# Re-staggered software pipeline of the memory-augmented attention phase (`attention1`): score prefetch, score copies, diagonal exclusion and top-32 search

A Trainium2 kernel in raw Bass, reviewed for correctness before it was run.

## The reference

~~~python
import numpy as np
import jax
import jax.numpy as jnp
def _softmax(x, axis=-1):
    return jax.nn.softmax(x, axis=axis)
def _gelu(x):
    return jax.nn.gelu(x, approximate=True)
def _silu(x):
    return jax.nn.silu(x)
def _sigmoid(x):
    return jax.nn.sigmoid(x)
def _layernorm(x, axis=-1, eps=1e-05):
    m = jnp.mean(x, axis=axis, keepdims=True)
    v = jnp.var(x, axis=axis, keepdims=True)
    return (x - m) / jnp.sqrt(v + eps)
def _scatter_add(tgt, idx, src, axis=0):
    return tgt.at[idx].add(src)
def _segment_sum(src, seg, n):
    return jax.ops.segment_sum(src, seg, n)
kernel_name = 'mk_lm_tower_d2_tok_ids256_r4_13b78b'
def setup_inputs(seed: int=0):
    np.random.seed(seed)
    _w = jnp.asarray
    def _rec_inputs():
        import jax
        import jax.numpy as jnp
        _rk = jax.random.key(seed)
        x = jax.random.randint(jax.random.fold_in(_rk, 1), (16, 512), 0, 4360, jnp.int32)
        return x
    x = _rec_inputs()
    def _L0_tok_setup():
        import jax, jax.numpy as jnp
        import numpy as np
        VOCAB = 4360
        PROJ = 64
        PAD_IDX = 0
        key = jax.random.key(seed)
        k1, k2 = jax.random.split(key)
        x = jax.random.randint(k1, (64, 512), 0, VOCAB, dtype=jnp.int64)
        W = jax.random.normal(k2, (PROJ, VOCAB), dtype=jnp.float32) * 0.02
        return {'x': x, 'W': W}
    _L0_tok_all = _L0_tok_setup()
    _L0_tok_in = {k: v for k, v in _L0_tok_all.items() if k in ('W',)}
    del _L0_tok_all
    def _L0_attn_setup():
        import jax, jax.numpy as jnp
        import numpy as np
        import math
        DIM = 64
        key = jax.random.key(seed)
        kx, kq, kk, kv = jax.random.split(key, 4)
        B, N, D = (2, 2048, DIM)
        x = jax.random.normal(kx, (B, N, D), dtype=jnp.float32)
        s = 1.0 / math.sqrt(D)
        Wq = jax.random.uniform(kq, (D, D), dtype=jnp.float32, minval=-s, maxval=s)
        Wk = jax.random.uniform(kk, (D, D), dtype=jnp.float32, minval=-s, maxval=s)
        Wv = jax.random.uniform(kv, (D, D), dtype=jnp.float32, minval=-s, maxval=s)
        return {'x': x, 'Wq': Wq, 'Wk': Wk, 'Wv': Wv}
    _L0_attn_all = _L0_attn_setup()
    _L0_attn_in = {k: v for k, v in _L0_attn_all.items() if k in ('Wq', 'Wk', 'Wv')}
    del _L0_attn_all
    def _L0_ffn_setup():
        import math
        import jax, jax.numpy as jnp
        import numpy as np
        CAPACITY_FACTOR = 1.25
        TOP_K = 2
        LN_EPS = 1e-05
        def _layer_norm(x, gamma, beta):
            mu = jnp.mean(x, axis=-1, keepdims=True)
            var = jnp.var(x, axis=-1, keepdims=True)
            return (x - mu) * jax.lax.rsqrt(var + LN_EPS) * gamma + beta
        key = jax.random.key(seed)
        ks = jax.random.split(key, 4)
        B, S, D, F, E = (8, 1024, 64, 128, 8)
        x = jax.random.normal(ks[0], (B, S, D), dtype=jnp.float32)
        Wr = jax.random.normal(ks[1], (D, E), dtype=jnp.float32) / np.sqrt(D)
        br = jnp.zeros((E,), jnp.float32)
        W1 = jax.random.normal(ks[2], (E, D, F), dtype=jnp.float32) / np.sqrt(D)
        b1 = jnp.zeros((E, F), jnp.float32)
        W2 = jax.random.normal(ks[3], (E, F, D), dtype=jnp.float32) / np.sqrt(F)
        b2 = jnp.zeros((E, D), jnp.float32)
        gamma = jnp.ones((D,), jnp.float32)
        beta = jnp.zeros((D,), jnp.float32)
        return {'x': x, 'Wr': Wr, 'br': br, 'W1': W1, 'b1': b1, 'W2': W2, 'b2': b2, 'gamma': gamma, 'beta': beta}
    _L0_ffn_all = _L0_ffn_setup()
    _L0_ffn_in = {k: v for k, v in _L0_ffn_all.items() if k in ('Wr', 'br', 'W1', 'b1', 'W2', 'b2', 'gamma', 'beta')}
    del _L0_ffn_all
    def _L1_attn_setup():
        import jax, jax.numpy as jnp
        import numpy as np
        B, N, DIM = (4, 512, 64)
        H, HD, M = (8, 32, 4)
        SPARSE_TOPK = 32
        key = jax.random.key(seed)
        ks = jax.random.split(key, 6)
        x = jax.random.normal(ks[0], (B, N, DIM), dtype=jnp.float32)
        w_qkv = jax.random.normal(ks[1], (DIM, 3 * H * HD), dtype=jnp.float32) * 0.02
        b_qkv = jnp.zeros((3 * H * HD,), dtype=jnp.float32)
        w_proj = jax.random.normal(ks[2], (H * HD, DIM), dtype=jnp.float32) * 0.02
        b_proj = jnp.zeros((DIM,), dtype=jnp.float32)
        scale = jnp.ones((1, H, 1, 1), dtype=jnp.float32)
        mem_k = jax.random.normal(ks[3], (H, M, HD), dtype=jnp.float32)
        mem_v = jax.random.normal(ks[4], (H, M, HD), dtype=jnp.float32)
        return {'x': x, 'w_qkv': w_qkv, 'b_qkv': b_qkv, 'w_proj': w_proj, 'b_proj': b_proj, 'scale': scale, 'mem_k': mem_k, 'mem_v': mem_v}
    _L1_attn_all = _L1_attn_setup()
    _L1_attn_in = {k: v for k, v in _L1_attn_all.items() if k in ('w_qkv', 'b_qkv', 'w_proj', 'b_proj', 'scale', 'mem_k', 'mem_v')}
    del _L1_attn_all
    def _L1_ffn_setup():
        import jax, jax.numpy as jnp
        import numpy as np
        B, T, IN_DIM = (64, 64, 64)
        HID, OUT_DIM = (128, 64)
        N_LAYERS, N_EXPERTS, N_SHARED = (2, 16, 1)
        key = jax.random.key(seed)
        ks = jax.random.split(key, 10)
        s = 0.02
        x = jax.random.normal(ks[0], (B, T, IN_DIM), dtype=jnp.float32)
        route_id = jax.random.randint(ks[1], (B,), 0, N_EXPERTS)
        Wi = jax.random.normal(ks[2], (HID, IN_DIM), dtype=jnp.float32) * s
        bi = jnp.zeros((HID,), dtype=jnp.float32)
        Wr = jax.random.normal(ks[3], (N_LAYERS, N_EXPERTS, HID, HID), dtype=jnp.float32) * s
        br = jax.random.normal(ks[4], (N_LAYERS, N_EXPERTS, HID), dtype=jnp.float32) * s
        Ws = jax.random.normal(ks[5], (N_LAYERS, N_SHARED, HID, HID), dtype=jnp.float32) * s
        bs = jax.random.normal(ks[6], (N_LAYERS, N_SHARED, HID), dtype=jnp.float32) * s
        Wo = jax.random.normal(ks[7], (OUT_DIM, HID), dtype=jnp.float32) * s
        bo = jnp.zeros((OUT_DIM,), dtype=jnp.float32)
        return {'x': x, 'route_id': route_id, 'Wi': Wi, 'bi': bi, 'Wr': Wr, 'br': br, 'Ws': Ws, 'bs': bs, 'Wo': Wo, 'bo': bo}
    _L1_ffn_all = _L1_ffn_setup()
    _L1_ffn_in = {k: v for k, v in _L1_ffn_all.items() if k in ('route_id', 'Wi', 'bi', 'Wr', 'br', 'Ws', 'bs', 'Wo', 'bo')}
    del _L1_ffn_all
    return {'x': x, 'L0_tok_W': _L0_tok_in['W'], 'L0_attn_Wq': _L0_attn_in['Wq'], 'L0_attn_Wk': _L0_attn_in['Wk'], 'L0_attn_Wv': _L0_attn_in['Wv'], 'L0_ffn_Wr': _L0_ffn_in['Wr'], 'L0_ffn_br': _L0_ffn_in['br'], 'L0_ffn_W1': _L0_ffn_in['W1'], 'L0_ffn_b1': _L0_ffn_in['b1'], 'L0_ffn_W2': _L0_ffn_in['W2'], 'L0_ffn_b2': _L0_ffn_in['b2'], 'L0_ffn_gamma': _L0_ffn_in['gamma'], 'L0_ffn_beta': _L0_ffn_in['beta'], 'L1_attn_w_qkv': _L1_attn_in['w_qkv'], 'L1_attn_b_qkv': _L1_attn_in['b_qkv'], 'L1_attn_w_proj': _L1_attn_in['w_proj'], 'L1_attn_b_proj': _L1_attn_in['b_proj'], 'L1_attn_scale': _L1_attn_in['scale'], 'L1_attn_mem_k': _L1_attn_in['mem_k'], 'L1_attn_mem_v': _L1_attn_in['mem_v'], 'L1_ffn_route_id': _L1_ffn_in['route_id'], 'L1_ffn_Wi': _L1_ffn_in['Wi'], 'L1_ffn_bi': _L1_ffn_in['bi'], 'L1_ffn_Wr': _L1_ffn_in['Wr'], 'L1_ffn_br': _L1_ffn_in['br'], 'L1_ffn_Ws': _L1_ffn_in['Ws'], 'L1_ffn_bs': _L1_ffn_in['bs'], 'L1_ffn_Wo': _L1_ffn_in['Wo'], 'L1_ffn_bo': _L1_ffn_in['bo']}
def reference(x, L0_tok_W, L0_attn_Wq, L0_attn_Wk, L0_attn_Wv, L0_ffn_Wr, L0_ffn_br, L0_ffn_W1, L0_ffn_b1, L0_ffn_W2, L0_ffn_b2, L0_ffn_gamma, L0_ffn_beta, L1_attn_w_qkv, L1_attn_b_qkv, L1_attn_w_proj, L1_attn_b_proj, L1_attn_scale, L1_attn_mem_k, L1_attn_mem_v, L1_ffn_route_id, L1_ffn_Wi, L1_ffn_bi, L1_ffn_Wr, L1_ffn_br, L1_ffn_Ws, L1_ffn_bs, L1_ffn_Wo, L1_ffn_bo):
    import jax
    import jax.numpy as jnp
    def _L0_tok_ref(x, W):
        import jax, jax.numpy as jnp
        import numpy as np
        VOCAB = 4360
        PROJ = 64
        PAD_IDX = 0
        out = jnp.take(W.T, x, axis=0)
        mask = (x != PAD_IDX)[..., None]
        return jnp.where(mask, out, jnp.zeros((), dtype=out.dtype))
    def _L0_attn_ref(x, Wq, Wk, Wv):
        import jax, jax.numpy as jnp
        import numpy as np
        import math
        DIM = 64
        Q = jnp.einsum('bnd,ed->bne', x, Wq)
        K = jnp.einsum('bnd,ed->bne', x, Wk)
        V = jnp.einsum('bnd,ed->bne', x, Wv)
        D = x.shape[-1]
        scores = jnp.einsum('bqd,bkd->bqk', Q, K) / jnp.sqrt(jnp.float32(D))
        attn = jax.nn.softmax(scores, axis=1)
        out = jnp.einsum('bqk,bkd->bqd', attn, V)
        return out
    def _L0_ffn_ref(x, Wr, br, W1, b1, W2, b2, gamma, beta):
        import math
        import jax, jax.numpy as jnp
        import numpy as np
        CAPACITY_FACTOR = 1.25
        TOP_K = 2
        LN_EPS = 1e-05
        def _layer_norm(x, gamma, beta):
            mu = jnp.mean(x, axis=-1, keepdims=True)
            var = jnp.var(x, axis=-1, keepdims=True)
            return (x - mu) * jax.lax.rsqrt(var + LN_EPS) * gamma + beta
        B, S, D = x.shape
        E = Wr.shape[1]
        N = B * S
        K = TOP_K
        logits = jnp.mean(x, axis=1) @ Wr + br
        routing_weights = jax.nn.softmax(logits, axis=-1)
        capacity = float(math.ceil(N * CAPACITY_FACTOR / E))
        expected_loads = routing_weights.sum(axis=0) * (N / B)
        scale = jnp.where(expected_loads > capacity, capacity / expected_loads, 1.0)
        routing_weights = jax.nn.softmax(routing_weights * scale, axis=-1)
        rw_tok = jnp.broadcast_to(routing_weights[:, None, :], (B, S, E)).reshape(N, E)
        top_w, top_i = jax.lax.top_k(rw_tok, K)
        top_w = jax.nn.softmax(top_w, axis=-1)
        xf = x.reshape(N, D)
        h = jax.nn.gelu(jnp.einsum('nd,edf->enf', xf, W1) + b1[:, None, :], approximate=False)
        y = jnp.einsum('enf,efd->end', h, W2) + b2[:, None, :]
        w_dense = jnp.zeros((N, E), x.dtype).at[jnp.arange(N)[:, None], top_i].add(top_w)
        out = jnp.einsum('ne,end->nd', w_dense, y).reshape(B, S, D)
        out = _layer_norm(out + x, gamma, beta)
        return out
    def _L1_attn_ref(x, w_qkv, b_qkv, w_proj, b_proj, scale, mem_k, mem_v):
        import jax, jax.numpy as jnp
        import numpy as np
        B, N, DIM = (4, 512, 64)
        H, HD, M = (8, 32, 4)
        SPARSE_TOPK = 32
        b, n, dim = x.shape
        h, m, hd = mem_k.shape
        qkv = (x @ w_qkv + b_qkv).reshape(b, n, 3, h, hd).transpose(2, 0, 3, 1, 4)
        q, k, v = (qkv[0], qkv[1], qkv[2])
        k = jnp.concatenate([k, jnp.broadcast_to(mem_k, (b, h, m, hd))], axis=2)
        v = jnp.concatenate([v, jnp.broadcast_to(mem_v, (b, h, m, hd))], axis=2)
        s = n + m
        scores = jnp.einsum('bhnd,bhsd->bhns', q, k) * hd ** (-0.5) * scale
        neg = -jnp.finfo(scores.dtype).max
        diag = jnp.arange(n)[:, None] == jnp.arange(s)[None, :]
        scores = jnp.where(diag, neg, scores)
        top = jax.lax.top_k(scores, SPARSE_TOPK)[0]
        vk = top[..., -1:]
        scores = jnp.where(scores < vk, neg, scores)
        attn = jax.nn.softmax(scores, axis=-1)
        out = jnp.einsum('bhns,bhsd->bhnd', attn, v)
        out = out.transpose(0, 2, 1, 3).reshape(b, n, h * hd)
        return out @ w_proj + b_proj
    def _L1_ffn_ref(x, route_id, Wi, bi, Wr, br, Ws, bs, Wo, bo):
        import jax, jax.numpy as jnp
        import numpy as np
        B, T, IN_DIM = (64, 64, 64)
        HID, OUT_DIM = (128, 64)
        N_LAYERS, N_EXPERTS, N_SHARED = (2, 16, 1)
        flat = x.reshape(-1, x.shape[-1])
        n_tok = flat.shape[0]
        route = jnp.repeat(route_id, n_tok // route_id.shape[0])
        h = jax.nn.relu(flat @ Wi.T + bi)
        n_layers, n_experts = (Wr.shape[0], Wr.shape[1])
        for l in range(n_layers):
            shared = (jnp.einsum('nd,shd->snh', h, Ws[l]) + bs[l][:, None, :]).mean(axis=0)
            routed = jnp.zeros_like(h)
            for e in range(n_experts):
                ye = h @ Wr[l, e].T + br[l, e]
                routed = routed + jnp.where((route == e)[:, None], ye, 0.0)
            h = jax.nn.relu(shared + routed + h)
        out = h @ Wo.T + bo
        return out.reshape(*x.shape[:-1], out.shape[-1])
    h = _L0_tok_ref(x, L0_tok_W)
    h = h + _L0_attn_ref(_layernorm(h, axis=-1), L0_attn_Wq, L0_attn_Wk, L0_attn_Wv)
    h = h + _L0_ffn_ref(_layernorm(h, axis=-1), L0_ffn_Wr, L0_ffn_br, L0_ffn_W1, L0_ffn_b1, L0_ffn_W2, L0_ffn_b2, L0_ffn_gamma, L0_ffn_beta)
    h = h + _L1_attn_ref(_layernorm(h, axis=-1), L1_attn_w_qkv, L1_attn_b_qkv, L1_attn_w_proj, L1_attn_b_proj, L1_attn_scale, L1_attn_mem_k, L1_attn_mem_v)
    h = h + _L1_ffn_ref(_layernorm(h, axis=-1), L1_ffn_route_id, L1_ffn_Wi, L1_ffn_bi, L1_ffn_Wr, L1_ffn_br, L1_ffn_Ws, L1_ffn_bs, L1_ffn_Wo, L1_ffn_bo)
    return h
_drawn_inputs = setup_inputs
def setup_inputs(seed=0):
    import zlib
    import numpy as np
    out = dict(_drawn_inputs(seed))
    spreads = {'L0_ffn_br': (0.0, 0.1),
     'L0_ffn_b1': (0.0, 0.1),
     'L0_ffn_b2': (0.0, 0.1),
     'L0_ffn_gamma': (1.0, 0.2),
     'L0_ffn_beta': (0.0, 0.1),
     'L1_attn_b_qkv': (0.0, 0.281),
     'L1_attn_b_proj': (0.0, 0.1),
     'L1_attn_scale': (1.0, 0.6),
     'L1_ffn_bi': (0.0, 0.646),
     'L1_ffn_bo': (0.0, 0.1)}
    factors = {'L1_attn_mem_k': 5.549,
     'L1_attn_mem_v': 4.496,
     'L1_ffn_Wi': 3.11,
     'L1_ffn_Wr': 7.974,
     'L1_ffn_br': 8.0,
     'L1_ffn_Ws': 6.979,
     'L1_ffn_bs': 8.0}
    for name, (base, spread) in spreads.items():
        noise = np.random.default_rng([zlib.crc32(name.encode()), seed]).standard_normal(out[name].shape)
        drawn = base * np.exp(spread * noise) if base else spread * noise
        out[name] = jnp.asarray(drawn.astype(out[name].dtype))
    for name, factor in factors.items():
        out[name] = (out[name] * factor).astype(out[name].dtype)
    return out
~~~

## The kernel before

This version passed the check below.

Parts that the change does not touch are left out, as marked.

~~~python
from contextlib import ExitStack, contextmanager
import concourse.bass as bass
from concourse import mybir
F32 = mybir.dt.float32
I32 = mybir.dt.int32
U32 = mybir.dt.uint32
ALU = mybir.AluOpType
ACT = mybir.ActivationFunctionType
AX = mybir.AxisListType
P = 128
B, S, D = 16, 512, 64
T = S // P
NT = B * T
EPS = 1e-5
E0, F0 = 8, 128
CAPACITY = 1280.0
H, HD, M = 8, 32, 4
SK = S + M
TOPK = 32
R, HID = 16, 128
HV = HD + 1
VM = HD + M
OW = T * HV
NH = B * H
FILL = -(2.0 ** 64)
STEEP = 2.0 ** 62
REMOVED = -3.0e38
PAIRS = B // 2
def spread(ap, width):
    return ap.unsqueeze(2).to_broadcast([ap.shape[0], ap.shape[1], width])
def tower(nc, a, out):
    ctx = ExitStack()
    with ctx:
        def sb(name, shape, dt=F32):
            return ctx.enter_context(nc.sbuf_tensor(name, shape, dt))
# ... lines 36 to 81 left out
def setup(nc, a, t):
    with phase(nc) as (ctx, take):
        wq = ctx.enter_context(nc.sbuf_tensor("wq", [D, D], F32))
        wk = ctx.enter_context(nc.sbuf_tensor("wk", [D, D], F32))
        q_scale = ctx.enter_context(nc.sbuf_tensor("q_scale", [D + 1, H], F32))
        mem_scale = ctx.enter_context(nc.sbuf_tensor("mem_scale", [HD, H], F32))
        mem_kT = ctx.enter_context(nc.sbuf_tensor("mem_kT", [HD, H, M], F32))
        w_qT = ctx.enter_context(nc.sbuf_tensor("w_qT", [HD, H, D + 1], F32))
        ps_mem = ctx.enter_context(nc.psum_tensor("ps_mem", [D + 1, H, M], F32))
        ps_mix = ctx.enter_context(nc.psum_tensor("ps_mix", [D, D], F32))
        sem = lambda name: take(nc.alloc_semaphore(name))
# ... lines 93 to 136 left out
        def _(pe):
            pe.wait_ge(loaded, 16 * len(loads))
            nc.tensor.matmul(ps_mix[:, :], wq[:, :], wk[:, :], start=True, stop=True).then_inc(mixed, 1)
            pe.wait_ge(scaled, 4)
            for head in range(H):
                last = nc.tensor.matmul(ps_mem[:, head, :], w_qT[:, head, :], mem_kT[:, head, :], start=True, stop=True)
            last.then_inc(mixed, 1)
        @block.scalar
# ... lines 145 to 151 left out
        def _(dve):
            dve.wait_ge(loaded, 16 * len(loads))
            nc.vector.tensor_scalar(q_scale[:, :], q_scale[:, :], HD ** -0.5, None, ALU.mult).then_inc(scaled, 1)
            nc.vector.tensor_scalar(mem_scale[:, :], mem_scale[:, :], HD ** -0.5, None, ALU.mult).then_inc(scaled, 1)
            dve.wait_ge(scaled, 2)
            wq_part = t["w_qk"][:, :, 0:HD]
# ... lines 158 to 165 left out
def attention0(nc, a, t):
    with phase(nc) as (ctx, take):
        def sb(name, shape, dt=F32):
            return [ctx.enter_context(nc.sbuf_tensor(f"a_{name}{u}", shape, dt)) for u in range(2)]
        def ps(name, shape):
            return [ctx.enter_context(nc.psum_tensor(f"a_{name}{u}", shape, F32)) for u in range(2)]
        def sem(name):
            return [take(nc.alloc_semaphore(f"a_{name}{u}")) for u in range(2)]
# ... lines 174 to 194 left out
        chain = take(nc.alloc_semaphore("a_chain"))
        gate = {e: take(nc.alloc_semaphore(f"a_gate_{e}")) for e in ("pool", "act", "dve", "pe")}
        block = ctx.enter_context(nc.Block())
        @block.gpsimd
        def _(pool):
# ... lines 200 to 202 left out
            with pool.Fori(0, PAIRS) as i:
                for u in range(2):
# ... lines 205 to 210 left out
                    for j in range(T):
                        nc.gpsimd.indirect_dma_start(
                            out=gathered_rows[u][:, j, :], out_offset=None, in_=a["table"],
                            in_offset=bass.IndirectOffsetOnAxis(ap=ids[u][:, j:j + 1].bitcast(U32), axis=0),
                        ).then_inc(gathered[u], 16)
# ... lines 216 to 233 left out
        def _(dve):
            count = [0]
            def link(ins):
                count[0] += 1
                ins.then_inc(chain, 1)
                dve.wait_ge(chain, count[0])
            def variance(u):
                for j in range(T):
# ... lines 242 to 254 left out
            with dve.Fori(0, PAIRS) as i:
                count[0] = 0
                for u in range(2):
                    dve.wait_ge(gathered[u], i * (16 * T) + 16 * T)
                    dve.sem_inc(gate["dve"], 1)
                    link(nc.vector.tensor_scalar(not_pad[u][:, :], ids[u][:, :], 0.0, None, ALU.not_equal))
                    dve.wait_ge(h_saved[u], i + 1)
                    nc.vector.tensor_tensor(h[u][:, :, :], gathered_rows[u][:, :, :], spread(not_pad[u][:, :], D),
# ... lines 263 to 265 left out
                    variance(u)
                    nc.vector.tensor_scalar(var_eps[u][:, :], mean_var[u][:, :, 1], EPS, None, ALU.add) \
                        .then_inc(var1[u], 1)
                for u in range(2):
                    dve.wait_ge(rstd1[u], i + 1)
                    normalise(xn, u).then_inc(xn_ready[u], 1)
                for k in range(T):
                    for u in range(2):
                        dve.wait_ge(score_ps[u], i * T + k + 1)
                        nc.vector.tensor_reduce(neg_max[u][:, k:k + 1], ps_sc[u][k % 2][:, :], AX.X, ALU.max,
                                                negate=True).then_inc(max_ready[u], 1)
                for u in range(2):
                    dve.wait_ge(exp_ready[u], i * T + T)
# ... lines 279 to 283 left out
                for u in range(2):
# ... lines 285 to 290 left out
                    variance(u)
                    nc.vector.tensor_scalar(var_eps[u][:, :], mean_var[u][:, :, 1], EPS, None, ALU.add) \
                        .then_inc(var2[u], 1)
                for u in range(2):
# ... lines 295 to 297 left out
                    normalise(x2, u).then_inc(x2_ready[u], 1)
                dve.sem_clear(chain)
        @block.tensor
        def _(pe):
# ... lines 302 to 305 left out
            with pe.Fori(0, PAIRS) as i:
# ... lines 307 to 311 left out
                for u in range(2):
                    pe.wait_ge(xT_sb[u], i + 1)
                    pe.sem_inc(gate["pe"], 1)
                    nc.tensor.matmul(ps_x[u][:, :], t["mix_qk"][:, :], xT[u][:, :], start=True, stop=True) \
                        .then_inc(mix_ps[u], 1)
                    pe.wait_ge(h_added[u], i + 1)
                    for k in range(T):
                        last = nc.tensor.matmul(ps_vo[u][:, k * D:(k + 1) * D], xT[u][:, k * P:(k + 1) * P],
                                                t["wv0T"][:, :], start=True, stop=True)
                    last.then_inc(v_ps[u], 1)
                for k in range(T):
                    for u in range(2):
# ... lines 324 to 327 left out
                        nc.tensor.matmul(ps_sc[u][k % 2][:, :], xT[u][:, k * P:(k + 1) * P], mixT[u][:, :],
                                         start=True, stop=True).then_inc(score_ps[u], 1)
                for u in range(2):
                    pe.wait_ge(v_ready[u], i + 1)
# ... lines 332 to 364 left out
def router(nc, t):
    with phase(nc) as (ctx, take):
        def sb(name, shape, dt=F32):
            return ctx.enter_context(nc.sbuf_tensor("r_" + name, shape, dt))
        means = sb("means", [D, B])
        load_rows = sb("load_rows", [B, B])
        top, neg_top, total, inv = sb("top", [B, 1]), sb("neg_top", [B, 1]), sb("total", [B, 1]), sb("inv", [B, 1])
        probs, shrink = sb("probs", [B, E0]), sb("shrink", [B, E0])
        best, best_at = sb("best", [B, 8]), sb("best_at", [B, 8], U32)
        pair = sb("pair", [B, 2])
        gate_row = sb("gate_row", [1, 2 * B])
        ps_logits = ctx.enter_context(nc.psum_tensor("r_logits", [B, E0], F32))
        ps_loads = ctx.enter_context(nc.psum_tensor("r_loads", [B, E0], F32))
        ps_gates = ctx.enter_context(nc.psum_tensor("r_gates", [P, 2 * B], F32))
        sem = lambda name: take(nc.alloc_semaphore("r_" + name))
# ... lines 380 to 384 left out
        def _(pe):
            pe.wait_ge(means_ready, 1)
            nc.tensor.matmul(ps_logits[:, :], means[:, :], t["w_route"][:, :], start=True, stop=False)
            nc.tensor.matmul(ps_logits[:, :], t["ones_row"][:, 0:B], t["b_route"][:, :], start=False, stop=True) \
                .then_inc(logits_ps, 1)
            pe.wait_ge(probs_ready, 1)
            nc.tensor.matmul(ps_loads[:, :], load_rows[:, :], probs[:, :], start=True, stop=True).then_inc(loads_ps, 1)
            pe.wait_ge(rows_in, 32)
            nc.tensor.matmul(ps_gates[:, :], t["ones_row"][:, :], gate_row[:, :], start=True, stop=True) \
                .then_inc(gates_ps, 1)
        @block.scalar
# ... lines 396 to 409 left out
        def _(dve):
            count = [0]
            def link(ins):
                count[0] += 1
                ins.then_inc(steps, 1)
                dve.wait_ge(steps, count[0])
            nc.vector.memset(load_rows[:, :], float(S))
            nc.vector.tensor_scalar(means[:, :], t["token_sums"][:, :], 1.0 / S, None, ALU.mult).then_inc(means_ready, 1)
            dve.wait_ge(logits_ps, 1)
            nc.vector.tensor_reduce(neg_top[:, :], ps_logits[:, :], AX.X, ALU.max, negate=True).then_inc(max_ready, 1)
            dve.wait_ge(exps, 1)
            link(nc.vector.reciprocal(inv[:, :], total[:, :]))
            nc.vector.tensor_scalar(probs[:, :], probs[:, :], inv[:, :], None, ALU.mult).then_inc(probs_ready, 1)
            dve.wait_ge(probs_ready, 1)
            dve.wait_ge(loads_ps, 1)
            link(nc.vector.reciprocal(shrink[:, :], ps_loads[:, :]))
            link(nc.vector.tensor_scalar(shrink[:, :], shrink[:, :], CAPACITY, 1.0, ALU.mult, ALU.min))
            link(nc.vector.tensor_tensor(shrink[:, :], shrink[:, :], probs[:, :], ALU.mult))
            nc.vector.tensor_reduce(neg_top[:, :], shrink[:, :], AX.X, ALU.max, negate=True).then_inc(max_ready, 1)
            dve.wait_ge(exps, 2)
            link(nc.vector.reciprocal(inv[:, :], total[:, :]))
            link(nc.vector.tensor_scalar(probs[:, :], probs[:, :], inv[:, :], None, ALU.mult))
            link(nc.vector.max(best[:, :], probs[:, :]))
            link(nc.vector.max_index(best_at[:, :], best[:, :], probs[:, :]))
            nc.vector.tensor_scalar(neg_top[:, :], best[:, 0:1], -1.0, None, ALU.mult).then_inc(max_ready, 1)
            dve.wait_ge(exps, 3)
            link(nc.vector.reciprocal(inv[:, :], total[:, :]))
            nc.vector.tensor_scalar(pair[:, :], pair[:, :], inv[:, :], None, ALU.mult).then_inc(pair_ready, 1)
        @block.sync
        def _(sp):
# ... lines 440 to 443 left out
def experts(nc, a, t):
    with phase(nc) as (ctx, take):
        def sb(name, shape, dt=F32):
            return [ctx.enter_context(nc.sbuf_tensor(f"e_{name}{u}", shape, dt)) for u in range(2)]
        def ps(name, shape):
            return [ctx.enter_context(nc.psum_tensor(f"e_{name}{u}", shape, F32)) for u in range(2)]
        def sem(name):
            return [take(nc.alloc_semaphore(f"e_{name}{u}")) for u in range(2)]
# ... lines 452 to 464 left out
        chain = take(nc.alloc_semaphore("e_chain"))
        gate = {e: take(nc.alloc_semaphore(f"e_gate_{e}")) for e in ("pool", "act", "dve", "pe")}
# ... lines 467 to 480 left out
        def _(pe):
            for u in range(2):
                pe.sem_inc(y_ps[u], 1)
            with pe.Fori(0, PAIRS) as i:
                for u in range(2):
                    pe.wait_ge(w_loaded[u], i * 96 + 96)
                    pe.sem_inc(gate["pe"], 1)
                    for k in range(2):
                        nc.tensor.matmul(ps_h[u][k][:, :], w1[u][:, k, :], t["normedT"][:, bass.ds(i * (2 * S) + u * S, S)],
                                         start=True, stop=True).then_inc(h_ps[u], 1)
                for u in range(2):
                    pe.wait_ge(w2_gated[u], i + 1)
                    pe.wait_ge(gelu_ready[u], i * 2 + 2)
                    for j in range(T):
                        for k in range(2):
                            nc.tensor.matmul(ps_y[u][:, j * D:(j + 1) * D], act_h[u][:, k, j * P:(j + 1) * P],
                                             w2g[u][:, k, :], start=(k == 0), stop=False)
                        for k in range(2):
                            last = nc.tensor.matmul(ps_y[u][:, j * D:(j + 1) * D], t["ones_row"][:, :],
                                                    b2g[u][:, k, :], start=False, stop=(k == 1))
                    last.then_inc(y_ps[u], 1)
                for u in range(2):
# ... lines 503 to 524 left out
        def _(dve):
            count = [0]
            def link(ins):
                count[0] += 1
                ins.then_inc(chain, 1)
                dve.wait_ge(chain, count[0])
            def variance(u, x):
                for j in range(T):
# ... lines 533 to 536 left out
                link(last)
                return nc.vector.tensor_scalar(var_eps[u][:, :], mean_var[u][:, :, 1], EPS, None, ALU.add)
            def normalise(dst, x, u):
                for j in range(T):
# ... lines 541 to 543 left out
            with dve.Fori(0, PAIRS) as i:
                count[0] = 0
                for u in range(2):
                    gates = t["gate_cols"][:, bass.ds(i * 4 + 2 * u, 2)]
# ... lines 548 to 565 left out
                for u in range(2):
                    dve.wait_ge(rstd2[u], i + 1)
                    normalise(x3, h, u).then_inc(x3_ready[u], 1)
                dve.sem_clear(chain)
        @block.gpsimd
        def _(pool):
# ... lines 572 to 596 left out
def attention1(nc, t):
    with phase(nc) as (ctx, take):
        def sb(name, shape, dt=F32):
            return ctx.enter_context(nc.sbuf_tensor("c_" + name, shape, dt))
        def sb2(name, shape, dt=F32):
            return [sb(f"{name}{u}", shape, dt) for u in range(2)]
        def ps(name, width):
            return ctx.enter_context(nc.psum_tensor("c_" + name, [P, width], F32))
        def sem(name):
            return take(nc.alloc_semaphore("c_" + name))
# ... lines 607 to 610 left out
        vals = sb2("vals", [P, T + 1, HV])
        scores = sb2("scores", [P, T, SK])
        left = sb2("left", [P, SK])
        largest = sb("largest", [P, T, TOPK])
        shift = sb("shift", [P, T, 2])
        factors = sb("factors", [P, 2])
# ... lines 617 to 628 left out
        s_ps, s_copied, v_ps, v_copied = sem("s_ps"), sem("s_copied"), sem("v_ps"), sem("v_copied")
        s_ready, found, shifts, dropped = sem("s_ready"), sem("found"), sem("shifts"), sem("dropped")
        subtracted, exps, expT_ps, expT_copied = sem("subtracted"), sem("exps"), sem("expT_ps"), sem("expT_copied")
        pv_done, o_copied = sem("pv_done"), sem("o_copied")
        chain = sem("chain")
        gate = {e: sem(f"gate_{e}") for e in ("pool", "act", "dve", "pe")}
        in_loop = NH - 2
        block = ctx.enter_context(nc.Block())
        STAGED = (48, 32)
        RING = T + 1
        O_CREDIT, S_CREDIT = 2 * T, 2 * RING
# ... lines 640 to 656 left out
        def _(pe):
            def project(n, u, turns):
                pe.wait_ge(staged[u], turns * STAGED[u])
                pe.wait_ge(s_copied, n * RING - 1 + S_CREDIT)
                nc.tensor.matmul(ps_s[u][0:2 * HD, :], w_qk[u][:, :], x_in[u][:, :], start=True, stop=True) \
                    .then_inc(s_ps, 1)
            def project_values():
                for j in range(T):
                    last = nc.tensor.matmul(ps_v[:, OW + j * 2 * VM:OW + (j + 1) * 2 * VM], x_in[0][:, j * P:(j + 1) * P],
                                            w_vm[:, :, :].rearrange("p h c -> p (h c)"), start=True, stop=True)
                return last
            def score(n, u, j):
                pe.wait_ge(s_copied, n * RING + max(j, 1) + S_CREDIT)
                nc.tensor.matmul(ps_s[(u + j + 1) % 2][:, :], qT[u][:, j * P:(j + 1) * P], kT[u][:, :],
                                 start=True, stop=True).then_inc(s_ps, 1)
            def turn_over(n, j):
                pe.wait_ge(exps, n * T + j + 1)
                for c in range(T):
                    nc.tensor.transpose(ps_t[j % 2][:, c * P:(c + 1) * P], masked[j % 2][:, c * P:(c + 1) * P],
                                        t["ident"][:, :])
                nc.tensor.transpose(ps_t[j % 2][0:M, S:S + P], masked[j % 2][:, S:SK], t["ident"][:, :]) \
                    .then_inc(expT_ps, 1)
            def apply(n, u, j, turns=None):
                pe.wait_ge(expT_copied, n * T + j + 1)
                if j == 0:
                    pe.wait_ge(v_copied, n + 1)
                    pe.wait_ge(mem_staged[u], turns * 16)
                for c in range(T + 1):
                    last = nc.tensor.matmul(ps_o[0:HV, j * P:(j + 1) * P], vals[u][:, c, :], expT[j % 2][:, c, :],
                                            start=(c == 0), stop=(c == T))
                last.then_inc(pv_done, 1)
            def queries_first(n):
                pe.wait_ge(o_copied, n + 1)
                pe.sem_inc(gate["pe"], 1)
                for j in range(T):
                    last = nc.tensor.transpose(ps_v[:, j * HV:(j + 1) * HV], oT[:, j * P:(j + 1) * P],
                                               t["ident"][0:HV, 0:HV])
                return last
            def head(n, u, turns, turns_next, first=False, last=False):
                if not last:
                    project(n + 1, 1 - u, turns_next)
                if not first:
                    apply(n - 1, 1 - u, T - 1)
                pe.wait_ge(v_copied, n + 1)
                made_values = project_values() if u == 1 and not last else None
                if not last:
                    score(n + 1, 1 - u, 0)
                if not first:
                    queries_first(n - 1).then_inc(v_ps, 1)
                else:
                    pe.sem_inc(v_ps, 1)
                turn_over(n, 0)
                for j in range(1, T):
                    if not last:
                        score(n + 1, 1 - u, j)
                    apply(n, u, j - 1, turns)
                    turn_over(n, j)
            pe.wait_ge(made, 1)
            pe.sem_inc(pv_done, O_CREDIT)
            project(0, 0, 1)
            project_values().then_inc(v_ps, 1)
            for j in range(T):
                score(0, 0, j)
            head(0, 0, 1, 1, first=True)
            with pe.Fori(0, in_loop // 2) as i:
                head(i * 2 + 1, 1, i + 1, i + 2)
                head(i * 2 + 2, 0, i + 2, i + 2)
            head(NH - 1, 1, NH // 2, None, last=True)
            apply(NH - 1, 1, T - 1)
            queries_first(NH - 1).then_inc(v_ps, 1)
        @block.scalar
        def _(act):
            def copy_qk(n, u):
                act.wait_ge(s_ps, n * RING + 1)
                nc.scalar.activation(qT[u][0:HD, :], ps_s[u][0:HD, :], ACT.Copy)
                nc.scalar.activation(kT[u][0:HD, :], ps_s[u][HD:2 * HD, :], ACT.Copy).then_inc(s_copied, 1)
            def copy_outputs(n):
                act.wait_ge(pv_done, n * T + T + O_CREDIT)
                nc.scalar.activation(oT[:, :], ps_o[0:HV, :], ACT.Copy).then_inc(o_copied, 1)
            def copy_values(n, u, outputs=True, values=True):
                act.wait_ge(v_ps, n + 1)
                if outputs:
                    act.sem_inc(gate["act"], 1)
                    last = nc.scalar.activation(t["heads"][:, bass.ds(n * OW - 2 * OW, OW)], ps_v[:, 0:OW], ACT.Copy)
                if values:
                    nc.scalar.activation(vals[u][:, 0:T, 0:HD], vm(u, 0, HD), ACT.Copy)
                    last = nc.scalar.activation(scores[u][:, :, S:SK], vm(u, HD, VM), ACT.Copy)
                last.then_inc(v_copied, 1)
            def copy_scores(n, u, j):
                act.wait_ge(s_ps, n * RING + j + 2)
                nc.scalar.activation(scores[u][:, j, 0:S], ps_s[(u + j + 1) % 2][:, :], ACT.Copy).then_inc(s_copied, 1)
            def drop(n, u, j):
                act.wait_ge(shifts, n * T + j + 1)
                nc.scalar.activation(masked[j % 2][:, :], scores[u][:, j, :], ACT.Relu, scale=-STEEP,
                                     bias=shift[:, j, 1:2]).then_inc(dropped, 1)
            def exponent(n, j):
                act.wait_ge(subtracted, n * T + j + 1)
                nc.scalar.activation(masked[j % 2][:, :], masked[j % 2][:, :], ACT.Exp, bias=shift[:, j, 0:1]) \
                    .then_inc(exps, 1)
            def copy_expT(n, j):
                act.wait_ge(expT_ps, n * T + j + 1)
                nc.scalar.activation(expT[j % 2][:, :, :], ps_t[j % 2][:, 0:(T + 1) * P].rearrange("p (c q) -> p c q", c=T + 1),
                                     ACT.Copy).then_inc(expT_copied, 1)
            def head(n, u, first=False, last=False):
                if not last:
                    copy_qk(n + 1, 1 - u)
                if not first:
                    copy_expT(n - 1, T - 1)
                drop(n, u, 0)
                if not last:
                    copy_scores(n + 1, 1 - u, 0)
                if not first:
                    copy_outputs(n - 1)
                exponent(n, 0)
                copy_values(n + 1, 1 - u, outputs=not first, values=not last)
                for j in range(1, T):
                    drop(n, u, j)
                    copy_expT(n, j - 1)
                    if not last:
                        copy_scores(n + 1, 1 - u, j)
                    exponent(n, j)
            act.wait_ge(made, 1)
            act.sem_inc(s_copied, S_CREDIT)
            copy_qk(0, 0)
            copy_values(0, 0, outputs=False)
            for j in range(T):
                copy_scores(0, 0, j)
            head(0, 0, first=True)
            with act.Fori(0, in_loop // 2) as i:
                head(i * 2 + 1, 1)
                head(i * 2 + 2, 0)
            head(NH - 1, 1, last=True)
            copy_expT(NH - 1, T - 1)
            copy_outputs(NH - 1)
            copy_values(NH + 1, 1, values=False)
            act.wait_ge(v_copied, NH + 2)
        @block.gpsimd
        def _(pool):
            def exclude_self(n, u, j):
                own = scores[u][:, j, j * P:(j + 1) * P]
                if j == 0:
                    pool.wait_ge(v_copied, n + 1)
                    pool.sem_inc(gate["pool"], 1)
                pool.wait_ge(s_copied, n * RING + j + 2 + S_CREDIT)
                pool.sem_inc(gate["pool"], 1)
                nc.gpsimd.affine_select(out=own, in_=own, compare_op=ALU.not_equal, fill=FILL, base=0,
                                        pattern=[[-1, P]], channel_multiplier=1).then_inc(s_ready, 1)
            def head(n, u, last=False):
                for j in range(T):
                    pool.wait_ge(found, n * T + j + 1)
                    nc.gpsimd.tensor_tensor(shift[:, j, :], largest[:, j, 0:TOPK:TOPK - 1], factors[:, :], ALU.mult) \
                        .then_inc(shifts, 1)
                    pool.wait_ge(dropped, n * T + j + 1)
                    nc.gpsimd.tensor_tensor(masked[j % 2][:, :], scores[u][:, j, :], masked[j % 2][:, :], ALU.subtract) \
                        .then_inc(subtracted, 1)
                    if not last:
                        exclude_self(n + 1, 1 - u, j)
            nc.gpsimd.memset(factors[:, 0:1], -1.0)
            nc.gpsimd.memset(factors[:, 1:2], STEEP).then_inc(gate["pool"], 1)
            pool.wait_ge(gate["pool"], 1)
            for j in range(T):
                exclude_self(0, 0, j)
            head(0, 0)
            with pool.Fori(0, in_loop // 2) as i:
                head(i * 2 + 1, 1)
                head(i * 2 + 2, 0)
            head(NH - 1, 1, last=True)
        @block.vector
        def _(dve):
            count = [0]
            def find(n, u, tiles):
                done = {}
                for j in tiles:
                    dve.wait_ge(s_ready, n * T + j + 1)
                dve.sem_inc(gate["dve"], 1)
                for c in range(0, TOPK, 8):
                    for j in tiles:
                        if c:
                            dve.wait_ge(chain, done[j])
                        source = left[j % 2][:, :] if c else scores[u][:, j, :]
                        top = nc.vector.max(largest[:, j, c:c + 8], source)
                        if c + 8 == TOPK:
                            top.then_inc(found, 1)
                        else:
                            top.then_inc(chain, 1)
                            count[0] += 1
                            done[j] = count[0]
                    if c + 8 == TOPK:
                        break
                    for j in tiles:
                        dve.wait_ge(chain, done[j])
                        source = left[j % 2][:, :] if c else scores[u][:, j, :]
                        nc.vector.match_replace(left[j % 2][:, :], largest[:, j, c:c + 8], source, REMOVED) \
                            .then_inc(chain, 1)
                        count[0] += 1
                        done[j] = count[0]
            def head(n, u):
                for j in range(0, T, 2):
                    find(n, u, (j, j + 1))
            for u in range(2):
                nc.vector.memset(x_in[u][D:D + 1, :], 1.0)
                nc.vector.memset(vals[u][:, :, :], 0.0)
                nc.vector.memset(qT[u][:, :], 0.0)
                nc.vector.memset(kT[u][:, :], 0.0)
                nc.vector.memset(ps_t[u][:, S:S + P], 0.0).then_inc(cleared, 1)
            dve.wait_ge(cleared, 2)
            for u in range(2):
                last = nc.vector.memset(vals[u][:, 0:T, HD:HV], 1.0)
                last = nc.vector.memset(vals[u][0:M, T, HD:HV], 1.0)
            last.then_inc(made, 1)
            dve.wait_ge(made, 1)
            head(0, 0)
            dve.sem_clear(chain)
            with dve.Fori(0, in_loop // 2) as i:
                count[0] = 0
                head(i * 2 + 1, 1)
                head(i * 2 + 2, 0)
                dve.sem_clear(chain)
            count[0] = 0
            head(NH - 1, 1)
def routed_ffn(nc, a, t, out):
    with phase(nc) as (ctx, take):
        def sb(name, shape, dt=F32):
            return [ctx.enter_context(nc.sbuf_tensor(f"d_{name}{u}", shape, dt)) for u in range(2)]
        def ps(name, shape):
            return [ctx.enter_context(nc.psum_tensor(f"d_{name}{u}", shape, F32)) for u in range(2)]
        def sem(name):
            return [take(nc.alloc_semaphore(f"d_{name}{u}")) for u in range(2)]
        w_routed = sb("w_routed", [P, T, 2, HID + 1])
        bias = sb("bias", [P, T, 2])
        inv = sb("inv", [P, H, T])
        attended = sb("attended", [P, T, H * HD])
        attendedT = sb("attendedT", [P, 2, S])
        h, xn, result = sb("h", [P, T, D]), sb("xn", [P, T, D]), sb("result", [P, T, D])
        stats, mean_var = sb("stats", [P, T, 6]), sb("mean_var", [P, T, 2])
        var_eps, rstd = sb("var_eps", [P, T]), sb("rstd", [P, T])
        xT = sb("xT", [D, S])
        g = [sb(f"g{l}_", [HID, S]) for l in range(3)]
        ps_a = ps("ps_a", [P, 2 * S])
        ps_g, ps_y = ps("ps_g", [P, S]), ps("ps_y", [P, S])
        w_loaded, bias_ready, attended_ready, aT_ps, aT_sb = (sem("w_loaded"), sem("bias_ready"),
                                                              sem("attended_ready"), sem("aT_ps"), sem("aT_sb"))
        y_ps, var, rstd_ready, xn_ready, xT_ps, xT_sb = (sem("y_ps"), sem("var"), sem("rstd_ready"), sem("xn_ready"),
                                                         sem("xT_ps"), sem("xT_sb"))
        g_ps, g_sb, out_ps, result_ready, stored = sem("g_ps"), sem("g_sb"), sem("out_ps"), sem("result_ready"), sem("stored")
        chain = take(nc.alloc_semaphore("d_chain"))
        gate = {e: take(nc.alloc_semaphore(f"d_gate_{e}")) for e in ("dve", "pe")}
        block = ctx.enter_context(nc.Block())
        @block.sync
        def _(sp):
            for u in range(2):
                sp.sem_inc(stored[u], 16)
            with sp.Fori(0, PAIRS) as i:
                for u in range(2):
                    sp.wait_ge(out_ps[u], i + 1)
                    for j in range(T):
                        route = sp.value_load(t["route_row"][0:1, bass.ds(i * (2 * T) + u * T + j, 1)],
# ... lines 914 to 937 left out
        def _(dve):
            count = [0]
            def link(ins):
                count[0] += 1
                ins.then_inc(chain, 1)
                dve.wait_ge(chain, count[0])
            for u in range(2):
                dve.sem_inc(result_ready[u], 1)
            with dve.Fori(0, PAIRS) as i:
                count[0] = 0
                for u in range(2):
                    ours = t["heads"][:, bass.ds(i * (2 * H * OW) + u * H * OW, H * OW)] \
# ... lines 950 to 956 left out
                for u in range(2):
# ... lines 958 to 966 left out
                    link(last)
                    nc.vector.tensor_scalar(var_eps[u][:, :], mean_var[u][:, :, 1], EPS, None, ALU.add).then_inc(var[u], 1)
                for u in range(2):
                    dve.wait_ge(rstd_ready[u], i + 1)
# ... lines 971 to 974 left out
                for u in range(2):
# ... lines 976 to 978 left out
                    nc.vector.tensor_tensor(result[u][:, :, :], h[u][:, :, :],
                                            ps_y[u][:, 0:T * D].rearrange("p (j d) -> p j d", j=T), ALU.add) \
                        .then_inc(result_ready[u], 1)
                dve.sem_clear(chain)
        @block.tensor
        def _(pe):
            def rows(u, lhs, rhs, b_row):
                for j in range(T):
                    for c, (l, r) in enumerate(zip(lhs, rhs)):
                        nc.tensor.matmul(ps_y[u][:, j * D:(j + 1) * D], l[:, j * P:(j + 1) * P], r, start=(c == 0),
                                         stop=False)
                    last = nc.tensor.matmul(ps_y[u][:, j * D:(j + 1) * D], t["ones_row"][:, :], b_row, start=False,
                                            stop=True)
                return last
            for u in range(2):
                pe.sem_inc(out_ps[u], 1)
            with pe.Fori(0, PAIRS) as i:
# ... lines 996 to 1013 left out
                for u in range(2):
                    pe.wait_ge(xT_sb[u], i + 1)
                    nc.tensor.matmul(ps_g[u][:, :], t["w_inT"][:, :], xT[u][:, :], start=True, stop=True) \
                        .then_inc(g_ps[u], 1)
                for l in range(2):
                    for u in range(2):
                        pe.wait_ge(g_sb[u], i * 3 + l + 1)
                        pe.wait_ge(w_loaded[u], i * (16 * T) + 16 * T)
                        nc.tensor.matmul(ps_g[u][:, :], t["w_shared"][:, l, :], g[l][u][:, :], start=True, stop=False)
                        for j in range(T):
                            last = nc.tensor.matmul(ps_g[u][:, j * P:(j + 1) * P], w_routed[u][:, j, l, 0:HID],
                                                    g[l][u][:, j * P:(j + 1) * P], start=False, stop=(j == T - 1))
                        last.then_inc(g_ps[u], 1)
                for u in range(2):
# ... lines 1028 to 1050 left out
def kernel(**inputs):
# ... lines 1052 to 1056 left out
    w_heads = np.concatenate([v["L1_attn_w_qkv"], row(v["L1_attn_b_qkv"])]).reshape(D + 1, 3, H, HD) \
        .transpose(0, 2, 1, 3).reshape(D + 1, H, 3 * HD)
    w_routed = np.concatenate([v["L1_ffn_Wr"].transpose(1, 3, 0, 2), v["L1_ffn_br"].transpose(1, 2, 0)[..., None]], axis=3)
    arrays = {
        "token_ids": v["x"].reshape(NT, P).T,
# ... lines 1062 to 1067 left out
        "L0_ffn_W1": v["L0_ffn_W1"],
        "w2_b1": np.concatenate([v["L0_ffn_W2"], v["L0_ffn_b1"][..., None]], axis=2),
        "L0_ffn_b2": v["L0_ffn_b2"],
        "L0_ffn_gamma": v["L0_ffn_gamma"],
# ... lines 1072 to 1088 left out
    }
    nc = bacc.Bacc("TRN2", target_bir_lowering=False, num_devices=1)
    feed, aps = {}, {}
    for name, x in arrays.items():
        feed["in_" + name] = np.ascontiguousarray(x)
        aps[name] = nc.dram_tensor("in_" + name, x.shape, mybir.dt.from_np(x.dtype), kind="ExternalInput").ap()
    out = nc.dram_tensor("out", (B, S, D), F32, kind="ExternalOutput").ap()
# ... lines 1096 to 1098 left out
~~~

## The change

The change tightens the per-head pipeline of `attention1`. TensorE issues the next head's score tiles one step earlier. ScalarE copies each of them out before the transposed exponentials, and GpSimd masks the diagonal of the next head's tile before it waits for `dropped`. VectorE's top-32 search becomes two streams of seven passes, one for even and one for odd query tiles. The odd stream runs three passes behind, so the last passes of tile 3 spill into the next head and, except at the start of head 0 and in the closing loop, the engine has an independent instruction between dependent ones.

~~~diff
--- before.py
+++ after.py
@@ -700,16 +700,17 @@
                 pe.wait_ge(v_copied, n + 1)
                 made_values = project_values() if u == 1 and not last else None
                 if not last:
                     score(n + 1, 1 - u, 0)
+                    score(n + 1, 1 - u, 1)
                 if not first:
                     queries_first(n - 1).then_inc(v_ps, 1)
                 else:
                     pe.sem_inc(v_ps, 1)
                 turn_over(n, 0)
                 for j in range(1, T):
-                    if not last:
-                        score(n + 1, 1 - u, j)
+                    if not last and j + 1 < T:
+                        score(n + 1, 1 - u, j + 1)
                     apply(n, u, j - 1, turns)
                     turn_over(n, j)
             pe.wait_ge(made, 1)
             pe.sem_inc(pv_done, O_CREDIT)
@@ -770,11 +771,11 @@
                 exponent(n, 0)
                 copy_values(n + 1, 1 - u, outputs=not first, values=not last)
                 for j in range(1, T):
                     drop(n, u, j)
-                    copy_expT(n, j - 1)
                     if not last:
                         copy_scores(n + 1, 1 - u, j)
+                    copy_expT(n, j - 1)
                     exponent(n, j)
             act.wait_ge(made, 1)
             act.sem_inc(s_copied, S_CREDIT)
             copy_qk(0, 0)
@@ -805,12 +806,14 @@
                 for j in range(T):
                     pool.wait_ge(found, n * T + j + 1)
                     nc.gpsimd.tensor_tensor(shift[:, j, :], largest[:, j, 0:TOPK:TOPK - 1], factors[:, :], ALU.mult) \
                         .then_inc(shifts, 1)
+                    if not last and j:
+                        exclude_self(n + 1, 1 - u, j)
                     pool.wait_ge(dropped, n * T + j + 1)
                     nc.gpsimd.tensor_tensor(masked[j % 2][:, :], scores[u][:, j, :], masked[j % 2][:, :], ALU.subtract) \
                         .then_inc(subtracted, 1)
-                    if not last:
+                    if not last and j == 0:
                         exclude_self(n + 1, 1 - u, j)
             nc.gpsimd.memset(factors[:, 0:1], -1.0)
             nc.gpsimd.memset(factors[:, 1:2], STEEP).then_inc(gate["pool"], 1)
             pool.wait_ge(gate["pool"], 1)
@@ -822,38 +825,40 @@
                 head(i * 2 + 2, 0)
             head(NH - 1, 1, last=True)
         @block.vector
         def _(dve):
-            count = [0]
-            def find(n, u, tiles):
-                done = {}
-                for j in tiles:
+            count, done = [0], [0, 0]
+            PASSES = 2 * (TOPK // 8) - 1
+            def step(n, u, j, k):
+                if k == 0:
                     dve.wait_ge(s_ready, n * T + j + 1)
-                dve.sem_inc(gate["dve"], 1)
-                for c in range(0, TOPK, 8):
-                    for j in tiles:
-                        if c:
-                            dve.wait_ge(chain, done[j])
-                        source = left[j % 2][:, :] if c else scores[u][:, j, :]
-                        top = nc.vector.max(largest[:, j, c:c + 8], source)
-                        if c + 8 == TOPK:
-                            top.then_inc(found, 1)
-                        else:
-                            top.then_inc(chain, 1)
-                            count[0] += 1
-                            done[j] = count[0]
-                    if c + 8 == TOPK:
-                        break
-                    for j in tiles:
-                        dve.wait_ge(chain, done[j])
-                        source = left[j % 2][:, :] if c else scores[u][:, j, :]
-                        nc.vector.match_replace(left[j % 2][:, :], largest[:, j, c:c + 8], source, REMOVED) \
-                            .then_inc(chain, 1)
-                        count[0] += 1
-                        done[j] = count[0]
-            def head(n, u):
-                for j in range(0, T, 2):
-                    find(n, u, (j, j + 1))
+                    dve.sem_inc(gate["dve"], 1)
+                elif done[j % 2]:
+                    dve.wait_ge(chain, done[j % 2])
+                eight = largest[:, j, k // 2 * 8:k // 2 * 8 + 8]
+                source = left[j % 2][:, :] if k >= 2 else scores[u][:, j, :]
+                if k % 2:
+                    done_pass = nc.vector.match_replace(left[j % 2][:, :], eight, source, REMOVED)
+                else:
+                    done_pass = nc.vector.max(eight, source)
+                if k == PASSES - 1:
+                    done_pass.then_inc(found, 1)
+                else:
+                    done_pass.then_inc(chain, 1)
+                    count[0] += 1
+                    done[j % 2] = count[0]
+            def head(n, u, first=False):
+                for k in range(T // 2 * PASSES):
+                    step(n, u, k // PASSES * 2, k % PASSES)
+                    behind = k - PASSES // 2
+                    if behind >= 0:
+                        step(n, u, behind // PASSES * 2 + 1, behind % PASSES)
+                    elif not first:
+                        step(None, 1 - u, T - 1, behind + PASSES)
+            def restart():
+                dve.wait_ge(chain, done[1])
+                dve.sem_clear(chain)
+                count[0], done[0], done[1] = 0, 0, 0
             for u in range(2):
                 nc.vector.memset(x_in[u][D:D + 1, :], 1.0)
                 nc.vector.memset(vals[u][:, :, :], 0.0)
                 nc.vector.memset(qT[u][:, :], 0.0)
@@ -864,17 +869,17 @@
                 last = nc.vector.memset(vals[u][:, 0:T, HD:HV], 1.0)
                 last = nc.vector.memset(vals[u][0:M, T, HD:HV], 1.0)
             last.then_inc(made, 1)
             dve.wait_ge(made, 1)
-            head(0, 0)
-            dve.sem_clear(chain)
+            head(0, 0, first=True)
+            restart()
             with dve.Fori(0, in_loop // 2) as i:
-                count[0] = 0
                 head(i * 2 + 1, 1)
                 head(i * 2 + 2, 0)
-                dve.sem_clear(chain)
-            count[0] = 0
+                restart()
             head(NH - 1, 1)
+            for k in range(PASSES - PASSES // 2, PASSES):
+                step(None, 1, T - 1, k)
 def routed_ffn(nc, a, t, out):
     with phase(nc) as (ctx, take):
         def sb(name, shape, dt=F32):
             return [ctx.enter_context(nc.sbuf_tensor(f"d_{name}{u}", shape, dt)) for u in range(2)]
~~~

## The check

The check is the build for the chip, then a run in the instruction-level simulator with its race detector on. The run must end, and the outputs must be finite and agree with the reference within bounds. The ways it can end:

A. it passes
B. a data race: two accesses to the same memory (SBUF, PSUM or DRAM) that nothing orders, a PSUM bank conflict among them
C. a semaphore race: a wait that different increments can meet, or an increment or clear that is not ordered with a wait and can change what the wait sees
D. deadlock or hang: instructions wait on each other for ever, whether the build finds the cycle, the simulator stops, or the run times out
E. NaN or inf turns up in an output or on the way
F. wrong values: finite, but they differ from the reference by more than the check allows
G. a read of memory that was never written or still holds another tile's data, or an access out of bounds
H. the build refuses the kernel: no space, an operand or instruction that the hardware rules do not allow, or a check of the builder such as low-precision accumulation
I. the chip stops the program with an error

## The review, before the run

**`chain` and the new search (least trusted).** `PASSES` is 7. In `head`, the even stream runs tiles 0 and 2 over k = 0..13. The odd stream has `behind` = 0..10, which is tile 1 passes 0..6 and tile 3 passes 0..3. Passes 4, 5 and 6 of tile 3 follow at k = 0..2 of the next head, or in the closing `range(4, 7)` loop. Every pass is issued exactly once.

`found` rises at k = 6 (tile 0), k = 9 (tile 1), k = 13 (tile 2) and k = 2 of the next head (tile 3). That is tile order, as GpSimd's `found, n * T + j + 1` needs.

The last instruction before `restart()` is tile 3 pass 3, so `done[1]` equals the full count (22 after head 0). The clear therefore comes after every increment. The unguarded pass 4 that follows, with `done[1]` zero, reads a `left[1]` whose write that wait already covered. `step(None, ...)` is only called with k >= 4, so `n` and `u` are not used.

**`left`.** Each pass from 1 on waits for the previous pass of its own stream. Pass 1 of a new tile overwrites `left[j % 2]` after a wait on a later VectorE instruction than the old reader. This is the pattern of the earlier version.

**`largest` (single buffer).** Pass 0 of head n+1 waits for `s_ready` from `exclude_self(n + 1, ..., j)`. For j >= 1 that call now comes before GpSimd's `dropped` wait, so the `dropped` wait no longer shows that `shift` has read `largest`.

Another path shows it. The call waits for `s_copied` of `copy_scores(n + 1, j)`, which ScalarE issues after `drop(n, u, j)`, which waits for `shifts`. Tile 0 keeps the old order.

**`shift`.** GpSimd rewrites `shift[:, j, :]` after waiting for `dropped` of the next tile, or of tile 0 of the next head when j = 3. ScalarE issues that drop after `exponent(n, j)`. Safe.

**`scores`.** `copy_scores(n + 1, j)` overwrites head n-1's tile. ScalarE has already passed `exponent(n - 1, 3)`, which follows all of head n-1's `found` and `subtracted`. The memory columns are covered by the `v_copied` wait in `exclude_self` for j = 0.

**`ps_s`.** Writes still alternate banks. `score(n+1, 1)` reuses the projection's bank and waits for `max(1, 1)`, so `copy_qk` has finished. Scores 2 and 3 wait for copies 0 and 1. The order of increments on `s_ps` and `s_copied` is unchanged, so the thresholds keep their meaning.

**`masked`, `ps_t`, `expT`.** `copy_expT(n, j-2)` still precedes `drop(n, j)`, and `apply` still precedes the matching `turn_over`. `ps_v` and `ps_o` keep their order too.

**Deadlock.**
- GpSimd at tile j posts `shifts`, then waits for copy j. ScalarE needs only `shifts` and score j for that.
- Score 1 is issued before `queries_first`, score 2 after `turn_over(n, 0)`, and score 3 after `turn_over(n, 1)`. ScalarE has already served the exponent each of those two `turn_over` calls needs.
- `found(n, 3)` now needs `s_ready(n + 1, 0)`. GpSimd posts it in head n at j = 0, needing `copy_values(n + 1)` and so `queries_first(n - 1)`. None of these needs tile 3 of head n.
- `found(n, 2)` needs `s_ready(n, 3)`, posted in GpSimd's head n-1 after `found(n - 1, 3)`, which comes at k = 2 of VectorE's head n. No cycle.
- The final head posts no exclusions; the trailing loop supplies the last `found`.

**Loop counts.** Head 0, 63 trips of two heads, and head 127 agree on the four compute engines. The `done` and `count` values are zero at each trip's start. `gate["dve"]` rises to 512, below what `s_copied` already reaches.

**Hidden lines.** The staging on the sync engine is not shown. Projection, value projection and score 0 keep their order, so a wait on `s_copied` or `pv_done` there should still hold.

**Numerics.** Each tile has the same max and replace sequence, with slices 0:8 to 24:32 and `scores` as source for passes 0 and 1. Results should be identical.

Chances: A 0.90, B 0.03, C 0.02, D 0.03, E 0.002, F 0.01, G 0.003, H 0.004, I 0.001.

Forecast: A

## The result

The version passed the check.

## Which parts matter

Each of these was run through the same check:

- the change without its part at lines 704 to 704 (from `if not first:`) of the kernel before: deadlocked ("DeadlockException: Deadlock detected! / simulate(): machine quiescent with 38 timeline(s) still parked — deadlock: /   core 0 I-1346: parked on DeviceAcquire { device: Engine { engine: PE, component: WAIT_STAGE }, role: OTHER, parts: DeviceParts { mask: 65535, mode: 0 } }")
- the change without its part at lines 710 to 711 (from `if not last:`) of the kernel before: failed with a data race ("PsumBankConflict: PSUM bank conflict (core 0): Activation READ(c_ps_s1) and the earlier PE WRITE(c_ps_s1) both use PSUM bank 1, partitions 0-31, and nothing orders them: the earlier instruction is PE instruction #911 and engine Activation is only synchronized with PE instructions through #905. Two engines may not access one 2048-byte PSUM bank within the same 32-partition quadrant at the same time, reads included and whether or not their bytes overlap (here partitions 0-127 on PE and 0-127 on Activation): the bank is one single-ported RAM per partition a")
- the change without its part at lines 826 to 877 (from `count = [0]`) of the kernel before: passed the check

## Why

**Scores through `ps_s`.** TensorE writes one projection and four scores per head, and `RING = T + 1` gives five increments on `s_ps`. The new line `score(n + 1, 1 - u, 1)` and the loop's `score(n + 1, 1 - u, j + 1)` together still issue scores 1 to 3 once each, after the unchanged call for score 0. Two runs show how narrow this is.

Without the inserted line, score 1 of the next head is never issued. By count in head 0, `s_ps` stands at 5 after the prologue. The projection and scores 0, 2 and 3 take it to 9, and ScalarE's copies 1 and 2 are let through by scores 2 and 3.

In ScalarE's code, `copy_scores(1, 1, 3)` stands before `copy_expT(0, 2)`, and it waits for 10. In TensorE's code, `apply(0, 0, 2)` stands before the next head's projection, the next increment. `apply` waits for `copy_expT`, so neither moves. The run deadlocked; the message names TensorE but no trip, so the place is derived from the counts.

Without the loop edit, score 1 is issued twice. Its wait, `n * RING + max(j, 1) + S_CREDIT`, asks only for the projection's copy, so the second write is not ordered against ScalarE's read of the first. In an even head the call passes `u` as 1, so the bank is `(1 + 1 + 1) % 2 = 1`, and the run reported a conflict on `c_ps_s1`.

In the full change, score 1 reuses the projection's bank after `copy_qk`. Scores 2 and 3 wait for copies 0 and 1. TensorE reaches them after `turn_over(n, 0)` and `turn_over(n, 1)`, whose `exps` come after those copies in ScalarE's code, so they do not block.

**Early exclusion and `largest`.** For j >= 1, `exclude_self(n + 1, 1 - u, j)` now precedes GpSimd's `dropped` wait. Its `s_copied` wait is met by `copy_scores`, which ScalarE issues after `drop(n, u, j)`, and `drop` waits for `shifts`. So `s_ready` still implies that `largest[:, j, :]` has been read.

**The search and `chain`.** The last instruction before each `restart()` is tile 3 pass 3. It makes `done[1]` 22 after head 0 and 48 per loop trip (24 per head), which is the full count. The wait therefore covers every increment before the clear. It also covers `left[1]`, which pass 4 then reads without a wait.

In the old search every `chain` increment had been waited for before its clear. Here pass 3's has not, so the bare old `dve.sem_clear(chain)` would be unordered with it (not run).

The change without its VectorE part passed. The old search therefore works with the new order of the other three engines, and the new search is not needed to make that order correct.

**Not settled.** No run leaves out the ScalarE swap, the GpSimd move or, by itself, the wait in `restart()`. Their safety rests on the pass of the whole and on reading. No timing is shown.

## On a chip

The score banks rely on semaphores alone: the Trainium skill's PSUM page says the chip does not arbitrate a bank collision but raises an error and returns wrong data. The ScalarE page says that `Exp` is a piecewise cubic which is not fp32-exact; agreement with the reference on a chip is not shown here. Nothing shown says whether the new interleaving is faster.

## The review in hindsight

The forecast of A was right. Two steps decided it: counting all seven passes of each tile across the head boundary, and showing that `done[1]` equals the full `chain` count before the clear. The remarks that banks alternate and that the increment order on `s_ps` is unchanged are the properties whose loss produced the deadlock and the bank conflict in the two TensorE runs.

One step was too short. "ScalarE needs only `shifts` and score j for that" skips the instructions ahead of `copy_scores` in ScalarE's own order, such as `exponent(n, j - 1)` and, for tile 1, `copy_values`. These have been served by then or depend on nothing later, so the conclusion stands, but a proof against deadlock should list them.

The review gave `chain` the least trust. The run without the VectorE part passed, so the rest of the change works without the new search, while both TensorE edits broke the kernel when left out alone.

## What to carry to other kernels

When a producer is moved one step earlier in a pipeline counted by semaphores, check that the prologue and the shifted loop together still issue each item exactly once. One item too few let later increments satisfy the wrong waits until the kernel deadlocked, and one too many wrote a PSUM bank with nothing to order the write against another engine's read. When a wait moves past a use that it used to protect, find the new path that orders the two before accepting the move.
